# A change to a kernel

A Trainium2 kernel in Tile for eight cores. Each change is traced through the code before it is run; then its result is given, and at the end why.

## The reference

~~~python
import numpy as np
import jax
import jax.numpy as jnp
def _softmax(x, axis=-1):
    return jax.nn.softmax(x, axis=axis)
def _gelu(x):
    return jax.nn.gelu(x, approximate=True)
def _silu(x):
    return jax.nn.silu(x)
def _sigmoid(x):
    return jax.nn.sigmoid(x)
def _layernorm(x, axis=-1, eps=1e-05):
    m = jnp.mean(x, axis=axis, keepdims=True)
    v = jnp.var(x, axis=axis, keepdims=True)
    return (x - m) / jnp.sqrt(v + eps)
def _scatter_add(tgt, idx, src, axis=0):
    return tgt.at[idx].add(src)
def _segment_sum(src, seg, n):
    return jax.ops.segment_sum(src, seg, n)
kernel_name = 'mk_adaln_ffn_d1_seqx_r4_936328'
def setup_float32(seed: int=0):
    np.random.seed(seed)
    _w = jnp.asarray
    def _rec_inputs():
        import jax
        import jax.numpy as jnp
        _rk = jax.random.key(0)
        x = -1.394e-06 + 0.9999 * jax.random.normal(jax.random.fold_in(_rk, 1), (16, 256, 512), jnp.float32)
        _lenS = 256 - jax.random.randint(jax.random.fold_in(_rk, 7), (16,), 0, max(1, 256 // 4) + 1, jnp.int32)
        _lenS2 = 256 - jax.random.randint(jax.random.fold_in(_rk, 8), (16,), 0, max(1, 256 // 4) + 1, jnp.int32)
        cond_2048 = -0.00499425 + 1.0058 * jax.random.normal(jax.random.fold_in(_rk, 11), (16, 512), jnp.float32)
        return (x, cond_2048)
    x, cond_2048 = _rec_inputs()
    def _L0_cond_setup():
        import jax, jax.numpy as jnp
        import numpy as np
        B, T, D = (16, 128, 512)
        key = jax.random.key(0)
        k0, k1, k2, k3 = jax.random.split(key, 4)
        scale = 1.0 / np.sqrt(D)
        return {'initial_state': jax.random.normal(k0, (B, D), jnp.float32), 'inputs': jax.random.normal(k1, (B, T, D), jnp.float32), 'W_ih': jax.random.normal(k2, (D, 3 * D), jnp.float32) * scale, 'W_hh': jax.random.normal(k3, (D, 3 * D), jnp.float32) * scale, 'b_ih': jnp.zeros((3 * D,), jnp.float32), 'b_hh': jnp.zeros((3 * D,), jnp.float32)}
    _L0_cond_all = _L0_cond_setup()
    _L0_cond_in = {k: v for k, v in _L0_cond_all.items() if k in ('W_ih', 'W_hh', 'b_ih', 'b_hh')}
    del _L0_cond_all
    def _L0_ffn_setup():
        import jax, jax.numpy as jnp
        import numpy as np
        TOP_K = 2
        key = jax.random.key(0)
        ks = jax.random.split(key, 5)
        B, T, D, E, H = (4, 512, 512, 8, 352)
        s = 1.0 / np.sqrt(D)
        sh = 1.0 / np.sqrt(H)
        return {'x': jax.random.normal(ks[0], (B, T, D), dtype=jnp.float32), 'Wg': jax.random.normal(ks[1], (E, D), dtype=jnp.float32) * s, 'W1': jax.random.normal(ks[2], (E, H, D), dtype=jnp.float32) * s, 'W2': jax.random.normal(ks[3], (E, H, D), dtype=jnp.float32) * s, 'W3': jax.random.normal(ks[4], (E, D, H), dtype=jnp.float32) * sh}
    _L0_ffn_all = _L0_ffn_setup()
    _L0_ffn_in = {k: v for k, v in _L0_ffn_all.items() if k in ('Wg', 'W1', 'W2', 'W3')}
    del _L0_ffn_all
    return {'x': x, 'cond_2048': cond_2048, 'L0_cond_W_ih': _L0_cond_in['W_ih'], 'L0_cond_W_hh': _L0_cond_in['W_hh'], 'L0_cond_b_ih': _L0_cond_in['b_ih'], 'L0_cond_b_hh': _L0_cond_in['b_hh'], 'L0_ffn_Wg': _L0_ffn_in['Wg'], 'L0_ffn_W1': _L0_ffn_in['W1'], 'L0_ffn_W2': _L0_ffn_in['W2'], 'L0_ffn_W3': _L0_ffn_in['W3']}
def reference_float32(x, cond_2048, L0_cond_W_ih, L0_cond_W_hh, L0_cond_b_ih, L0_cond_b_hh, L0_ffn_Wg, L0_ffn_W1, L0_ffn_W2, L0_ffn_W3):
    import jax
    import jax.numpy as jnp
    def _L0_cond_ref(initial_state, inputs, W_ih, W_hh, b_ih, b_hh):
        import jax, jax.numpy as jnp
        import numpy as np
        B, T, D = (16, 128, 512)
        def cell(h, x):
            gi = x @ W_ih + b_ih
            gh = h @ W_hh + b_hh
            i_r, i_z, i_n = jnp.split(gi, 3, axis=-1)
            h_r, h_z, h_n = jnp.split(gh, 3, axis=-1)
            r = jax.nn.sigmoid(i_r + h_r)
            z = jax.nn.sigmoid(i_z + h_z)
            n = jnp.tanh(i_n + r * h_n)
            h_new = (1.0 - z) * n + z * h
            return (h_new, h_new)
        xs = jnp.swapaxes(inputs, 0, 1)
        _, hs = jax.lax.scan(cell, initial_state, xs)
        return jnp.swapaxes(hs, 0, 1)
    def _L0_ffn_ref(x, Wg, W1, W2, W3):
        import jax, jax.numpy as jnp
        import numpy as np
        TOP_K = 2
        E = Wg.shape[0]
        scores = jnp.einsum('btd,ed->bte', x, Wg)
        topk_s, topk_i = jax.lax.top_k(scores, TOP_K)
        probs = jax.nn.softmax(topk_s, axis=-1)
        onehot = (topk_i[..., None] == jnp.arange(E)).astype(x.dtype)
        w = jnp.einsum('btk,btke->bte', probs, onehot)
        y = jnp.zeros_like(x)
        for e in range(E):
            h = jax.nn.silu(jnp.einsum('btd,hd->bth', x, W1[e])) * jnp.einsum('btd,hd->bth', x, W2[e])
            y = y + w[..., e:e + 1] * jnp.einsum('bth,dh->btd', h, W3[e])
        return y
    x = x + _L0_ffn_ref(_L0_cond_ref(cond_2048, x, L0_cond_W_ih, L0_cond_W_hh, L0_cond_b_ih, L0_cond_b_hh), L0_ffn_Wg, L0_ffn_W1, L0_ffn_W2, L0_ffn_W3)
    return x
_drawn_inputs = setup_float32
def setup_float32(seed=0):
    import zlib
    import numpy as np
    out = dict(_drawn_inputs(seed))
    spreads = {'L0_cond_b_ih': (0.0, 0.1), 'L0_cond_b_hh': (0.0, 0.323)}
    factors = {'cond_2048': 3.616}
    for name, (base, spread) in spreads.items():
        noise = np.random.default_rng([zlib.crc32(name.encode()), seed]).standard_normal(out[name].shape)
        drawn = base * np.exp(spread * noise) if base else spread * noise
        out[name] = jnp.asarray(drawn.astype(out[name].dtype))
    for name, factor in factors.items():
        out[name] = (out[name] * factor).astype(out[name].dtype)
    return out
def setup_inputs():
    return {k: jnp.asarray(v).astype(jnp.bfloat16) for k, v in setup_float32(0).items()}
def reference(**inputs):
    out = reference_float32(**{k: v.astype(jnp.float32) for k, v in inputs.items()})
    return jax.tree.map(lambda v: v.astype(jnp.bfloat16), out)
~~~

## The kernel

This version passes the check below. Parts that the changes do not touch are left out, as marked.

~~~python
import concourse.bass as bass
import concourse.tile as tile
from concourse import mybir
from concourse.libnrt import PhysicalAddress, get_dma_mask_from_physical, logical_to_physical_core_id
from concourse.masks import make_identity
ACT = mybir.ActivationFunctionType
OP = mybir.AluOpType
F32 = mybir.dt.float32
BF = mybir.dt.bfloat16
L = 8
C = 32
NB = 2
NC = NB * C
PASSES = 3
M = L // 2
RING = 8
CAP = 256
TOL = 2.0 ** -14
def input_shard_spec():
    ax = ("core_a", "core_b", "hbm")
    return {"x": (ax, None, None), "cond_2048": (ax, None)}
def kernel(tc: tile.TileContext, ins: dict, outs: list) -> None:
# ... lines 23 to 28 left out
    NT = 24
    with tc.sbuf_pool(name="const", bufs=1) as cp, tc.sbuf_pool(name="work", bufs=2) as wp:
# ... lines 31 to 34 left out
        stage = cp.tile([128, 128], BF, name="stage")
# ... lines 36 to 40 left out
        xt = w3p.tile([128, 4, 512], BF, name="xt")
# ... lines 42 to 44 left out
        wih_s = w3p.tile([128, 4, 1536], BF, name="wih_s")
        whh_s = w3p.tile([128, 4, 1536], BF, name="whh_s")
# ... lines 47 to 51 left out
        def late(i):
            tc.add_manual_dep(i.ins, last.ins.name, mybir.DependencyInfo(mybir.DependencyClass.Sync, mybir.DependencyReason.DATA), reason="recurrent weights first")
        w1t = cp.tile([128, 4, 2848], BF, name="w1t")
        w2t = cp.tile([128, 4, 2848], BF, name="w2t")
        nc.gpsimd.memset(w1t[:, :, 2816:2848], 0.0)
        nc.gpsimd.memset(w2t[:, :, 2816:2848], 0.0)
        w3t = cp.tile([128, NT, 512], BF, name="w3t")
# ... lines 59 to 65 left out
        for k in range(4):
            t = w3s.tile([128, 8, 384], BF, name="w3n")
# ... lines 68 to 71 left out
        xres = cp.tile([128, 4, 512], BF, name="xres")
        xv = x[:, :, :].rearrange("b (c l) d -> (b c) l d", l=L)
        for lo in range(2):
            late(nc.sync.dma_start(out=xres[lo * 64:(lo + 1) * 64, :, :], in_=xv[:, lo:L:2, :]))
        ident = cp.tile([128, 128], BF, name="ident")
        make_identity(nc, ident[:])
        ones = cp.tile([128, 1], BF, name="ones")
        nc.vector.memset(ones[:], 1.0)
        iota8 = cp.tile([128, 8], F32, name="iota8")
        nc.gpsimd.iota(iota8[:], pattern=[[1, 8]], base=0, channel_multiplier=0,
                       allow_small_or_imprecise_dtypes=True)
        iota8e = cp.tile([128, 8], F32, name="iota8e")
        nc.gpsimd.iota(iota8e[:], pattern=[[CAP, 8]], base=0, channel_multiplier=0,
                       allow_small_or_imprecise_dtypes=True)
        iotac = cp.tile([128, 128], BF, name="iotac")
        nc.gpsimd.iota(iotac[:], pattern=[[1, 128]], base=0, channel_multiplier=0,
                       allow_small_or_imprecise_dtypes=True)
        iota16 = cp.tile([128, 128], BF, name="iota16")
        nc.gpsimd.iota(iota16[:], pattern=[[0, 8], [1, 16]], base=0, channel_multiplier=0,
                       allow_small_or_imprecise_dtypes=True)
        tok2 = cp.tile([128, 2], F32, name="tok2")
        nc.gpsimd.iota(tok2[:], pattern=[[256, 2]], base=0, channel_multiplier=2,
                       allow_small_or_imprecise_dtypes=True)
        allone = cp.tile([128, 128], BF, name="allone")
        nc.gpsimd.memset(allone[:], 1.0)
        before = cp.tile([128, 128], BF, name="before")
        nc.gpsimd.affine_select(out=before[:], in_=allone[:], compare_op=OP.is_gt, fill=0.0, base=0,
                                pattern=[[1, 128]], channel_multiplier=-1)
        pcol = cp.tile([128, 8], F32, name="pcol")
# ... lines 101 to 105 left out
        mod16 = cp.tile([128, 8, 16], F32, name="mod16")
        prow = cp.tile([128, 8, 16], F32, name="prow")
        nc.gpsimd.iota(mod16[:], pattern=[[0, 8], [1, 16]], base=0, channel_multiplier=0,
                       allow_small_or_imprecise_dtypes=True)
        pmod = cp.tile([128, 1], F32, name="pmod")
        nc.gpsimd.iota(pmod[:], pattern=[[0, 1]], base=0, channel_multiplier=1,
                       allow_small_or_imprecise_dtypes=True)
        pdiv = cp.tile([128, 8], F32, name="pdiv")
        psum16 = cp.tile([128, 1], F32, name="psum16")
        nc.vector.tensor_tensor(out=pdiv[:], in0=pcol[:], in1=iota8[:], op=OP.mult)
        nc.vector.tensor_reduce(out=psum16[:], in_=pdiv[:], axis=mybir.AxisListType.X, op=OP.add)
        nc.vector.scalar_tensor_tensor(out=pmod[:], in0=psum16[:], scalar=-16.0, in1=pmod[:], op0=OP.mult, op1=OP.add)
        nc.vector.tensor_scalar(out=prow[:], in0=mod16[:], scalar1=pmod[:], scalar2=None, op0=OP.is_equal)
        neg1 = cp.tile([128, 1], BF, name="neg1")
        nc.vector.memset(neg1[:], -1.0)
        hs4 = cp.tile([128, 512, 4], BF, name="hs4")
        hgr = [cp.tile([128, CAP + 1, 4], BF, name=f"hg{i}") for i in range(RING)]
        gidx = [cp.tile([128, 129], mybir.dt.uint16, name=f"gidx{i}") for i in range(2)]
        for t in gidx:
            nc.gpsimd.memset(t[:, 128:129], 0)
        pr = cp.tile([128, 2, 4], F32, name="pr")
        cidx = cp.tile([128, 4, 2, 8], mybir.dt.uint16, name="cidx")
        cnt = cp.tile([1, 18], mybir.dt.int32, name="cnt")
        mx = cp.tile([128, 4, 8], F32, name="mx")
        ix = cp.tile([128, 4, 8], mybir.dt.uint32, name="ix")
        s_all = [cp.tile([128, CAP], BF, name=f"s{i}") for i in range(3)]
        for t in s_all:
            nc.gpsimd.memset(t[:], 0.0)
        yv = [cp.tile([128, CAP, 8, 4], BF, name=f"yv{i}") for i in range(2)]
        for t in yv:
            nc.gpsimd.memset(t[:], 0.0)
        fin = cp.tile([128, 4, NB, C], BF, name="fin")
        hsx = [cp.tile([128, 4, NB, 34], BF, name=f"hsx{i}") for i in range(2)]
        for i in range(2):
            nc.vector.memset(hsx[i][:], 0.0)
        ha = cp.tile([128, 2, L, NC], BF, name="ha")
        hb = cp.tile([128, 2, L, NC], BF, name="hb")
        hh = [ha, hb]
        brz = cp.tile([128, 12], F32, name="brz")
        bhn = cp.tile([128, 4, NC], BF, name="bhn")
        wgt = cp.tile([128, 4, 8], BF, name="wgt")
        gi = w3p.tile([128, 12, L, NC], BF, name="gi")
        with tc.psum_pool(name="ps0", bufs=1) as ps0, tc.psum_pool(name="ps1", bufs=4) as ps1:
            stp = ps0.tile([128, 128], BF, name="stp")
# ... lines 150 to 157 left out
            for m in range(12):
                g = ps1.tile([128, 512], F32, name="g")
# ... lines 160 to 163 left out
                if m % 2:
                    nc.vector.tensor_scalar(out=gi[:, m], in0=src, scalar1=brz[:, m:m + 1], scalar2=None, op0=OP.add)
                else:
                    nc.scalar.activation(out=gi[:, m], in_=src, func=ACT.Identity, bias=brz[:, m:m + 1])
        def hs(k):
            return hh[k // 2][:, k % 2].rearrange("p l n -> p (l n)")
        pxg = tc.psum_pool(name="psx", bufs=1)
        px = pxg.__enter__()
        sm = px.tile([128, 512], F32, name="sm")
        lists = px.tile([128, 512], F32, name="lists")
        tht = lists[:].bitcast(BF).rearrange("p (c d) -> p c d", c=2)
        bank = [px.tile([128, 512], F32, name=f"bank{i}") for i in range(6)]
        for t in bank[0:3]:
            nc.vector.memset(t[:, CAP:2 * CAP], 0.0)
        gate = {(g, X): bank[i][:, 0:2 * NC].rearrange("p (m n) -> p m n", m=2)
                for i, (g, X) in enumerate((g, X) for g in "rnz" for X in range(2))}
        def score(j):
            cols = slice((j + 2) % 4 * 128, (j + 2) % 4 * 128 + 128)
            sc = sm[:, j * 8:(j + 1) * 8]
            for k in range(4):
                nc.tensor.matmul(sc, lhsT=hs(k)[:, cols], rhs=wgt[:, k, :], start=(k == 0), stop=(k == 3), skip_group_check=True)
            scs = wp.tile([128, 8], F32, name="scs")
            nc.vector.tensor_copy(out=scs[:], in_=sc)
            nc.vector.max(out=mx[:, j, :], in_=scs[:])
            nc.vector.max_index(out=ix[:, j, :], in_max=mx[:, j, :], in_values=scs[:])
        def spread(j, engs):
            for X in range(2):
                src = hh[X][:, :, (2 * j + M) % L:(2 * j + M) % L + 2, :].rearrange("p k l n -> p k (l n)")
                dst = hs4[:, j * 128:(j + 1) * 128, 2 * X:2 * X + 2].rearrange("p n k -> p k n")
                if engs[X] is nc.scalar:
                    nc.scalar.copy(out=dst, in_=src)
                else:
                    engs[X].tensor_copy(out=dst, in_=src)
        rt = {}
        def route1(hf, ve):
            js = slice(2 * hf, 2 * hf + 2)
            ixf = wp.tile([128, 2, 2], F32, name="ixf")
            ve.tensor_copy(out=ixf[:], in_=ix[:, js, 0:2].rearrange("p j c -> p c j"))
            oc = wp.tile([128, 2, 2, 8], F32, name="oc")
            nc.vector.tensor_tensor(out=oc[:].rearrange("p c j e -> p (c j) e"),
                             in0=ixf[:].rearrange("p c j -> p (c j)").unsqueeze(2).to_broadcast([128, 4, 8]),
                             in1=iota8[:].unsqueeze(1).to_broadcast([128, 4, 8]), op=OP.is_equal)
            oo = wp.tile([128, 2, 8], BF, name="oo")
            ve.tensor_tensor(out=oo[:], in0=oc[:, 0], in1=oc[:, 1], op=OP.add)
            rt[hf] = oc, oo
        def route2(hf, ve):
            js = slice(2 * hf, 2 * hf + 2)
            oc, oo = rt[hf]
            rp = sm[:, 32 + hf * 16:48 + hf * 16].rearrange("p (j e) -> p j e", e=8)
            nc.tensor.matmul(rp, lhsT=before[:], rhs=oo[:], start=True, stop=False, skip_group_check=True)
            nc.tensor.matmul(rp[:, 1, :], lhsT=allone[:], rhs=oo[:, 0, :], start=False, stop=True, skip_group_check=True)
            tot = sm[0:1, 64 + hf * 8:72 + hf * 8]
            for q in range(2):
                nc.tensor.matmul(tot, lhsT=ones[:], rhs=oo[:, q, :], start=(q == 0), stop=(q == 1), skip_group_check=True)
            at = wp.tile([128, 2, 8], F32, name="at")
            nc.vector.tensor_tensor(out=at[:], in0=rp, in1=iota8e[:].unsqueeze(1).to_broadcast([128, 2, 8]), op=OP.add)
            sl = wp.tile([128, 2, 2, 8], F32, name="sl")
            nc.vector.tensor_tensor(out=sl[:].rearrange("p c j e -> p c (j e)"), in0=oc[:].rearrange("p c j e -> p c (j e)"),
                             in1=at[:].rearrange("p j e -> p (j e)").unsqueeze(1).to_broadcast([128, 2, 16]), op=OP.mult)
            so = wp.tile([128, 2, 2], F32, name="so")
            nc.vector.tensor_reduce(out=so[:].rearrange("p j c -> p c j"), in_=sl[:], axis=mybir.AxisListType.X, op=OP.add)
            sof = so[:].rearrange("p j c -> p (j c)")
            hi0 = wp.tile([128, 4], F32, name="hi0")
            hi = wp.tile([128, 4], F32, name="hi")
            lo = wp.tile([128, 4], F32, name="lo")
            nc.vector.tensor_scalar(out=hi0[:], in0=sof, scalar1=1.0 / 16, scalar2=-15.0 / 32, op0=OP.mult, op1=OP.add)
            nc.vector.tensor_scalar(out=hi0[:], in0=hi0[:], scalar1=1.5 * 2.0 ** 23, scalar2=None, op0=OP.add)
            nc.vector.tensor_scalar(out=hi[:], in0=hi0[:], scalar1=-1.5 * 2.0 ** 23, scalar2=None, op0=OP.add)
            nc.vector.scalar_tensor_tensor(out=lo[:], in0=hi[:], scalar=-16.0, in1=sof, op0=OP.mult, op1=OP.add)
            rt[hf] = hi, lo, so, sof, tot
        def route2b(hf, ve):
            hi, lo, so, sof, tot = rt[hf]
            lh = wp.tile([128, 4, 128], BF, name="lh")
            hh_ = wp.tile([128, 4, 128], BF, name="hh_")
            for q in range(4):
                nc.vector.tensor_scalar(out=lh[:, q, :], in0=iota16[:], scalar1=lo[:, q:q + 1], scalar2=None, op0=OP.is_equal)
                nc.vector.tensor_scalar(out=hh_[:, q, :], in0=iotac[:], scalar1=hi[:, q:q + 1], scalar2=tok2[:, q // 2:q // 2 + 1],
                                 op0=OP.is_equal, op1=OP.mult)
            nc.vector.tensor_scalar(out=cnt[:, hf * 8:hf * 8 + 8], in0=tot, scalar1=1.0, scalar2=None, op0=OP.max)
            nc.vector.tensor_reduce(out=cnt[:, 16 + hf:17 + hf], in_=cnt[:, hf * 8:hf * 8 + 8], axis=mybir.AxisListType.X, op=OP.max)
            rt[hf] = hi, lo, so, sof, lh, hh_
        def route3(hf, ve):
            js = slice(2 * hf, 2 * hf + 2)
            hi, lo, so, sof, lh, hh_ = rt[hf]
            gl = lists[:, hf * 128:hf * 128 + 128]
            for q in range(4):
                nc.tensor.matmul(gl, lhsT=lh[:, q, :], rhs=hh_[:, q, :],
                                 start=(q == 0), stop=(q == 3), skip_group_check=True)
            nc.vector.tensor_copy(out=gidx[hf][:, 0:128], in_=gl)
        def route4(hf, ve):
            js = slice(2 * hf, 2 * hf + 2)
            hi, lo, so, sof, lh, hh_ = rt[hf]
            ef = wp.tile([128, 2, 2], F32, name="ef")
            ve.tensor_scalar(out=ef[:], in0=ix[:, js, 0:2], scalar1=1.0 - 8.0 * CAP, scalar2=None, op0=OP.mult)
            yo = wp.tile([128, 4], F32, name="yo")
            nc.vector.scalar_tensor_tensor(out=yo[:], in0=sof, scalar=8.0, in1=ef[:].rearrange("p j c -> p (j c)"), op0=OP.mult, op1=OP.add)
            sb = wp.tile([128, 4, 8], F32, name="sb")
            nc.vector.scalar_tensor_tensor(out=sb[:], in0=yo[:].unsqueeze(2).to_broadcast([128, 4, 8]),
                                    scalar=2.0, in1=pcol[:].unsqueeze(1).to_broadcast([128, 4, 8]),
                                    op0=OP.mult, op1=OP.mult)
            lst = sm[:, 80 + hf * 32:112 + hf * 32]
            nc.tensor.matmul(lst, lhsT=prow[:].rearrange("p a b -> p (a b)"), rhs=sb[:].rearrange("p a b -> p (a b)"),
                             start=True, stop=True, skip_group_check=True)
            nc.vector.tensor_copy(out=cidx[:, js].rearrange("p j c s -> p (j c s)"), in_=lst)
            dm = wp.tile([128, 2], F32, name="dm")
            ve.tensor_tensor(out=dm[:], in0=mx[:, js, 0], in1=mx[:, js, 1], op=OP.subtract)
            th = wp.tile([128, 2], F32, name="th")
            nc.scalar.activation(out=th[:], in_=dm[:], func=ACT.Tanh, scale=0.5)
            for c in range(2):
                ve.tensor_scalar(out=pr[:, c, js], in0=th[:], scalar1=0.5 - c, scalar2=0.5, op0=OP.mult, op1=OP.add)
        def gather(i):
            hf, e = divmod(i, 8)
            nc.gpsimd.indirect_copy(out=hgr[i % RING][:].rearrange("p n k -> p (n k)").bitcast(F32).rearrange("p (n k) -> p n k", k=2),
                                    data=hs4[:, hf * 256:hf * 256 + 256, :].rearrange("p n k -> p (n k)").bitcast(F32).rearrange("p (n k) -> p n k", k=2),
                                    idxs=gidx[hf][:, e * 16:e * 16 + 17], i_know_this_is_slow=True)
        why = "a count of at most CAP tokens, at least one after the max with 1"
        pn = [nc.tensor.shape_register(i) for i in range(16)]
        pg = [nc.tensor.shape_register(16 + i) for i in range(16)]
        an = [nc.scalar.shape_register(i) for i in range(16)]
        a2 = [nc.scalar.shape_register(16 + i) for i in range(8)]
        ay = [nc.scalar.shape_register(24 + i) for i in range(8)]
        cv = {}
        def counts(hf):
            _, v = nc.values_load_multi_w_load_instructions(
                cnt[0:1, hf * 8:hf * 8 + 8], engines=[mybir.EngineType.PE, mybir.EngineType.Activation], min_val=1, max_val=CAP,
                skip_runtime_bounds_check_because=why)
            nc.tensor.move_shape(pn[hf * 8:hf * 8 + 4], [[(1, c)] for c in v[0:4]])
            nc.tensor.move_shape(pg[hf * 8:hf * 8 + 4], [[(4, c)] for c in v[0:4]])
            nc.tensor.move_shape(pn[hf * 8 + 4:hf * 8 + 8], [[(1, c)] for c in v[4:8]])
            nc.tensor.move_shape(pg[hf * 8 + 4:hf * 8 + 8], [[(4, c)] for c in v[4:8]])
            for q in range(0, 8, 4):
                nc.scalar.move_shape(an[hf * 8 + q:hf * 8 + q + 4], [[(1, c)] for c in v[q:q + 4]])
            cv[hf] = v
        def counts2(hf):
            v = cv[hf]
            for q in range(0, 8, 4):
                nc.scalar.move_shape(a2[q:q + 4], [[(1, c), (CAP, 2)] for c in v[q:q + 4]])
                nc.scalar.move_shape(ay[q:q + 4], [[(32, c), (1, 2)] for c in v[q:q + 4]])
        if True:
            def one_step(prev, cur, l):
                with tc.manual_schedule(engines={mybir.EngineType.PE, mybir.EngineType.Activation, mybir.EngineType.DVE}):
                    step(prev, cur, l)
            def step(prev, cur, l):
                def hk(k):
                    if l == 0:
                        return prev[:, k, :, 1:33]
                    return hh[k // 2][:, k % 2, l - 1, :]
                def hold(X):
                    if l == 0:
                        return prev[:, 2 * X:2 * X + 2, :, 1:33]
                    return hh[X][:, :, l - 1, :].rearrange("p k (b c) -> p k b c", b=NB)
                def hnew(X):
                    if cur is fin:
                        return fin[:, 2 * X:2 * X + 2, :, :]
                    if l < L - 1:
                        return hh[X][:, :, l, :].rearrange("p k (b c) -> p k b c", b=NB)
                    return cur[:, 2 * X:2 * X + 2, :, 2:34]
                cell(hk, hold, hnew, lambda m: gi[:, m:m + 2, l, :])
            def cell(hk, hold, hnew, gin):
                ps = gate
                def inject(gname, X):
                    m0 = {"r": 0, "z": 4, "n": 8}[gname]
                    src = bhn[:, 2 * X:2 * X + 2, :] if gname == "n" else gin(m0 + 2 * X)
                    nc.tensor.matmul(ps[gname, X], lhsT=ident[:], rhs=src, start=True, stop=False, skip_group_check=True)
                def mm(gname, X, ks):
                    m0 = {"r": 0, "z": 4, "n": 8}[gname] + 2 * X
                    for mi in range(2):
                        for k in ks:
                            nc.tensor.matmul(ps[gname, X][:, mi, :],
                                             lhsT=whh_s[:, k, (m0 + mi) * 128:(m0 + mi + 1) * 128],
                                             rhs=hk(k), start=False, stop=False, skip_group_check=True)
                KA, KB, KK = (0, 1), (2, 3), (0, 1, 2, 3)
# ... lines 336 to 353 left out
                T = {}
                for X in range(2):
                    for nm in ("r", "z", "zc", "u", "n", "v", "w"):
                        T[nm, X] = wp.tile([128, 2, NC], BF, name=f"{nm}{X}")
                def sig(g, X, scale=1.0, dst=None):
                    nc.scalar.activation(out=T[dst or g, X][:], in_=ps[g, X], func=ACT.Sigmoid, scale=scale)
                def tanh(X):
                    nc.scalar.activation(out=T["n", X][:], in_=T["u", X][:], func=ACT.Tanh)
                def f4(a):
                    return a.rearrange("p k (b c) -> p k b c", b=NB)
                def umul(X):
                    nc.vector.tensor_tensor(out=T["u", X][:], in0=ps["n", X], in1=T["r", X][:], op=OP.mult)
                def uadd(X):
                    nc.vector.tensor_tensor(out=T["u", X][:], in0=T["u", X][:], in1=gin(8 + 2 * X), op=OP.add)
                def vmul(X):
                    nc.vector.tensor_tensor(out=f4(T["v", X][:]), in0=f4(T["z", X][:]), in1=hold(X), op=OP.mult)
                def wmul(X):
                    nc.vector.tensor_tensor(out=T["w", X][:], in0=T["zc", X][:], in1=T["n", X][:], op=OP.mult)
                def hadd(X):
                    nc.vector.tensor_tensor(out=hnew(X), in0=f4(T["v", X][:]), in1=f4(T["w", X][:]), op=OP.add)
# ... lines 374 to 391 left out
            def ends():
                for X in range(2):
                    nc.gpsimd.tensor_copy(out=hh[X][:, :, L - 1, :].rearrange("p k (b c) -> p k b c", b=NB),
                                          in_=hsx[0][:, 2 * X:2 * X + 2, :, 2:34])
            def differ(e0, e1, n):
                d = wp.tile([128, 4, NB, C], BF, name="d")
                d2 = wp.tile([128, 4, NB, C], BF, name="d2")
                q2 = wp.tile([128, 4, NB, C], BF, name="q2")
                chk = sm[0:1, 144:144 + n * NB].rearrange("p (b c) -> p b c", b=NB)
                for X in range(2):
                    ks = slice(2 * X, 2 * X + 2)
                    nc.vector.tensor_tensor(out=d[:, ks, :, 0:n], in0=e1(X), in1=e0(X), op=OP.subtract)
                    nc.vector.tensor_tensor(out=d2[:, ks, :, 0:n], in0=d[:, ks, :, 0:n], in1=d[:, ks, :, 0:n], op=OP.mult)
                    for k in range(2):
                        nc.scalar.activation(out=q2[:, 2 * X + k, :, 0:n], in_=e1(X)[:, k], func=ACT.Square, scale=TOL ** 0.5)
                for k in range(4):
                    nc.tensor.matmul(chk, lhsT=ones[:], rhs=d2[:, k, :, 0:n], start=(k == 0), stop=False, skip_group_check=True)
                    nc.tensor.matmul(chk, lhsT=neg1[:], rhs=q2[:, k, :, 0:n], start=False, stop=(k == 3), skip_group_check=True)
                cm = wp.tile([1, 1], F32, name="cm")
                nc.vector.tensor_reduce(out=cm[:], in_=chk, axis=mybir.AxisListType.XY, op=OP.max)
                nc.vector.tensor_scalar(out=ci[:], in0=cm[:], scalar1=0.0, scalar2=None, op0=OP.is_gt)
            warm = cp.tile([128, 1], F32, name="warm")
            nc.vector.memset(warm[:], 0.0)
            ci = cp.tile([1, 1], mybir.dt.int32, name="ci")
# ... lines 416 to 470 left out
        for X in range(2):
            nc.vector.tensor_copy(out=hh[X][:, :, M - 1, :].rearrange("p k (b c) -> p k b c", b=NB), in_=fin[:, 2 * X:2 * X + 2])
        w3sg.__exit__(None, None, None)
        w3g.__exit__(None, None, None)
        evg = tc.sbuf_pool(name="moe", bufs=1, reuse_waits="tile")
        evp = evg.__enter__()
        wq = tc.sbuf_pool(name="moew", bufs=3, reuse_waits="tile")
        mp = wq.__enter__()
        every = [evp.tile([128, 8, 512], BF, name=f"every{j}") for j in range(4)]
        if True:
            ccg = tc.collective(replica_groups=[list(range(8))], shared_outs=[t[:] for t in every], sems=4)
            cc = ccg.__enter__()
            ov = out[:, :, :].rearrange("(r b) (c l) d -> (b c) r l d", r=8, l=L)
            def send(j):
                for arm in tc.SwitchCoreId([mybir.EngineType.Pool, mybir.EngineType.SP], n=256):
                    rank = arm.logical % 8
                    first = arm.logical - rank
                    phys = [logical_to_physical_core_id(first + r, arm.pa.node_id) for r in range(8)]
                    if rank:
                        to = PhysicalAddress.from_phys(phys[0])
                        cc.remote_dma(every[j][:, rank, :], every[j][:, 0, :], remote_sem=cc.sems[j], local_sem=None,
                                      pid=to.pnc, routing_id=to.rid,
                                      dma_engine_mask=get_dma_mask_from_physical(arm.pa.phys, phys[0]))
                    else:
                        if j == 0:
                            cc.wait_entry_barrier(synchronizes=[every[0][:]])
                        got = sum(bin(get_dma_mask_from_physical(p, phys[0])).count("1") for p in phys[1:])
                        cc.wait_inc(cc.sems[j], got, acquire=[every[j][:]])
                        for lo in range(2):
                            nc.sync.dma_start(out=ov[:, :, (2 * j + M) % L + lo, :], in_=every[j][lo * 64:(lo + 1) * 64, :, :])
            hg, gs = {}, {}
            abt = [t[:].rearrange("p (w n) -> p w n", w=2) for t in bank[0:3]]
            gyt = [t[:].rearrange("p (w n) -> p w n", w=2) for t in bank[3:6]]
            turnc = [0]
            def gy():
                turnc[0] += 1
                return gyt[turnc[0] % 3]
            def up(i):
                hf, e = divmod(i, 8)
                gs[i] = mp.tile([128, 3, CAP], BF, name="gs")
                for t, h0 in enumerate((0, 128, 256)):
                    ab = abt[t]
                    for w, wt in enumerate((w1t, w2t)):
                        for k in range(4):
                            nc.tensor.matmul(ab[:, w, :].shape_from_register(pn[i]),
                                             lhsT=wt[:, k, e * 352 + h0:e * 352 + h0 + 128],
                                             rhs=hgr[i % RING][:, 0:CAP, k].shape_from_register(pg[i]),
                                             start=(k == 0), stop=(k == 3), skip_group_check=True)
                    st = s_all[t]
                    nc.scalar.activation(out=st[:, :].shape_from_register(an[i]),
                                         in_=ab[:, 0, :].shape_from_register(an[i]), func=ACT.Silu)
                    nc.vector.tensor_tensor(out=gs[i][:, t, :], in0=ab[:, 1, :], in1=st[:, :], op=OP.mult)
            def down(i):
                hf, e = divmod(i, 8)
                for m2 in range(2):
                    y = gy()
                    for mi in range(2):
                        m = 2 * m2 + mi
                        for t, h0 in enumerate((0, 128, 256)):
                            nc.tensor.matmul(y[:, mi, :].shape_from_register(pn[i]),
                                             lhsT=w3t[:, e * 3 + t, m * 128:(m + 1) * 128],
                                             rhs=gs[i][:, t, :].shape_from_register(pn[i]),
                                             start=(t == 0), stop=(t == 2), skip_group_check=True)
                    nc.scalar.activation(
                        out=yv[hf][:, :, e, 2 * m2:2 * m2 + 2].rearrange("p s k -> p k s").shape_from_register(ay[e]),
                        in_=y.shape_from_register(a2[e]), func=ACT.Copy)
            gts, tts = {}, {}
            def pick(hf):
                gt = mp.tile([128, 2, 2, 128, 4], BF, name="gt")
                gts[hf] = gt
                def read(n):
                    nc.gpsimd.indirect_copy(out=gt[:].rearrange("p a c n k -> p (a c n) k").bitcast(F32),
                                            data=yv[hf][:, 0:n].rearrange("p s e k -> p (s e) k").bitcast(F32),
                                            idxs=cidx[:, 2 * hf:2 * hf + 2].rearrange("p j c s -> p (j c s)"),
                                            i_know_this_is_slow=True)
                top = nc.values_load(cnt[0:1, 16 + hf:17 + hf], engines=[mybir.EngineType.Pool], min_val=1, max_val=CAP)
                with tc.If(top > 88) as cmp:
                    read(CAP)
                with cmp.Else():
                    read(88)
            def turn(j, tt):
                tts[j] = tt
                for c in range(2):
                    for k in range(4):
                        nc.tensor.transpose(tts[j][:, c, k * 128:(k + 1) * 128], gts[j // 2][:, j % 2, c, :, k], ident[:])
            def finish(j):
                tt = tts[j]
                a0 = mp.tile([128, 512], BF, name="a0")
                a1 = mp.tile([128, 512], BF, name="a1")
                nc.scalar.activation(out=a1[:], in_=tt[:, 1, :], func=ACT.Copy, scale=pr[:, 1, j:j + 1])
                nc.vector.scalar_tensor_tensor(out=a0[:], in0=tt[:, 0, :], scalar=pr[:, 0, j:j + 1], in1=xres[:, (j + 2) % 4, :],
                                               op0=OP.mult, op1=OP.add)
                nc.vector.tensor_tensor(out=every[j][:, 0, :], in0=a0[:], in1=a1[:], op=OP.add)
                send(j)
            for i in range(4, 8):
                gather(i)
            for i in range(17):
                if i < 16:
                    up(i)
                if i >= 1:
                    down(i - 1)
                if i == 0:
                    score(3)
                    spread(3, (nc.scalar, nc.vector))
                    route1(1, nc.vector)
                    route2(1, nc.vector)
                    route2b(1, nc.vector)
                if i == 1:
                    route3(1, nc.vector)
                if i == 2:
                    route4(1, nc.vector)
                    for q in range(8, 11):
                        gather(q)
                if 2 < i < 8:
                    gather(i + 8)
                if i == 6:
                    counts(1)
                if i == 8:
                    counts2(1)
                if i == 12:
                    pick(0)
                if i in (14, 15):
                    turn(i - 14, tht)
                    finish(i - 14)
            pick(1)
            tail = bank[3][:].bitcast(BF).rearrange("p (c d) -> p c d", c=2)
            turn(2, tht)
            turn(3, tail)
            finish(2)
            finish(3)
            ccg.__exit__(None, None, None)
        pxg.__exit__(None, None, None)
        wq.__exit__(None, None, None)
        evg.__exit__(None, None, None)
~~~

## The check

Each version is built for the chip and then run in the instruction-level simulator with its race detector on. The run must end, and the outputs must be finite and agree with the reference within bounds. A version can fail by a data race, a semaphore race, a deadlock, NaN or inf, wrong values, a read of memory that it has not written, or a refusal by the build. The simulator fills memory that was never written with NaN and refuses most reads of bytes that still belong to an earlier tile. Tile gives a tile its slot at its first write; tiles of one tag take their slots in the order in which the code first writes them, while other ready work may be reordered; a deadlock over slots is found when the kernel is built.

## Change 1, to the kernel above

~~~diff
--- before.py
+++ after.py
@@ -14,6 +14,7 @@
 PASSES = 3
 M = L // 2
 RING = 8
+EA = 5
 CAP = 256
 TOL = 2.0 ** -14
 def input_shard_spec():
@@ -124,16 +125,19 @@
         for t in gidx:
             nc.gpsimd.memset(t[:, 128:129], 0)
         pr = cp.tile([128, 2, 4], F32, name="pr")
-        cidx = cp.tile([128, 4, 2, 8], mybir.dt.uint16, name="cidx")
-        cnt = cp.tile([1, 18], mybir.dt.int32, name="cnt")
+        cidx = [cp.tile([128, 2, 2, 8], mybir.dt.uint16, name=f"cidx{i}") for i in range(3)]
+        cnt = cp.tile([1, 16], mybir.dt.int32, name="cnt")
         mx = cp.tile([128, 4, 8], F32, name="mx")
         ix = cp.tile([128, 4, 8], mybir.dt.uint32, name="ix")
         s_all = [cp.tile([128, CAP], BF, name=f"s{i}") for i in range(3)]
         for t in s_all:
             nc.gpsimd.memset(t[:], 0.0)
-        yv = [cp.tile([128, CAP, 8, 4], BF, name=f"yv{i}") for i in range(2)]
+        parts = [(0, 0, 8), (1, 0, EA), (1, EA, 8)]
+        yv = [cp.tile([128, 1 + CAP * (e1 - e0), 4], BF, name=f"yv{i}") for i, (_, e0, e1) in enumerate(parts)]
         for t in yv:
             nc.gpsimd.memset(t[:], 0.0)
+        negid = cp.tile([128, 128], BF, name="negid")
+        nc.vector.tensor_scalar(out=negid[:], in0=ident[:], scalar1=-1.0, scalar2=None, op0=OP.mult)
         fin = cp.tile([128, 4, NB, C], BF, name="fin")
         hsx = [cp.tile([128, 4, NB, 34], BF, name=f"hsx{i}") for i in range(2)]
         for i in range(2):
@@ -171,7 +175,6 @@
         px = pxg.__enter__()
         sm = px.tile([128, 512], F32, name="sm")
         lists = px.tile([128, 512], F32, name="lists")
-        tht = lists[:].bitcast(BF).rearrange("p (c d) -> p c d", c=2)
         bank = [px.tile([128, 512], F32, name=f"bank{i}") for i in range(6)]
         for t in bank[0:3]:
             nc.vector.memset(t[:, CAP:2 * CAP], 0.0)
@@ -240,7 +243,6 @@
                 nc.vector.tensor_scalar(out=hh_[:, q, :], in0=iotac[:], scalar1=hi[:, q:q + 1], scalar2=tok2[:, q // 2:q // 2 + 1],
                                  op0=OP.is_equal, op1=OP.mult)
             nc.vector.tensor_scalar(out=cnt[:, hf * 8:hf * 8 + 8], in0=tot, scalar1=1.0, scalar2=None, op0=OP.max)
-            nc.vector.tensor_reduce(out=cnt[:, 16 + hf:17 + hf], in_=cnt[:, hf * 8:hf * 8 + 8], axis=mybir.AxisListType.X, op=OP.max)
             rt[hf] = hi, lo, so, sof, lh, hh_
         def route3(hf, ve):
             js = slice(2 * hf, 2 * hf + 2)
@@ -253,24 +255,30 @@
         def route4(hf, ve):
             js = slice(2 * hf, 2 * hf + 2)
             hi, lo, so, sof, lh, hh_ = rt[hf]
-            ef = wp.tile([128, 2, 2], F32, name="ef")
-            ve.tensor_scalar(out=ef[:], in0=ix[:, js, 0:2], scalar1=1.0 - 8.0 * CAP, scalar2=None, op0=OP.mult)
-            yo = wp.tile([128, 4], F32, name="yo")
-            nc.vector.scalar_tensor_tensor(out=yo[:], in0=sof, scalar=8.0, in1=ef[:].rearrange("p j c -> p (j c)"), op0=OP.mult, op1=OP.add)
-            sb = wp.tile([128, 4, 8], F32, name="sb")
-            nc.vector.scalar_tensor_tensor(out=sb[:], in0=yo[:].unsqueeze(2).to_broadcast([128, 4, 8]),
-                                    scalar=2.0, in1=pcol[:].unsqueeze(1).to_broadcast([128, 4, 8]),
-                                    op0=OP.mult, op1=OP.mult)
-            lst = sm[:, 80 + hf * 32:112 + hf * 32]
-            nc.tensor.matmul(lst, lhsT=prow[:].rearrange("p a b -> p (a b)"), rhs=sb[:].rearrange("p a b -> p (a b)"),
-                             start=True, stop=True, skip_group_check=True)
-            nc.vector.tensor_copy(out=cidx[:, js].rearrange("p j c s -> p (j c s)"), in_=lst)
+            for w, (h, e0, e1) in enumerate(parts):
+                if h != hf:
+                    continue
+                yo = wp.tile([128, 4], F32, name="yo")
+                ve.tensor_scalar(out=yo[:], in0=sof, scalar1=1.0 - CAP * e0, scalar2=None, op0=OP.add)
+                if e1 - e0 < 8:
+                    inside = wp.tile([128, 4], F32, name="inside")
+                    nc.vector.tensor_scalar(out=inside[:], in0=sof, scalar1=CAP * (e0 or e1) - 0.5, scalar2=None,
+                                            op0=OP.is_gt if e0 else OP.is_lt)
+                    ve.tensor_tensor(out=yo[:], in0=yo[:], in1=inside[:], op=OP.mult)
+                sb = wp.tile([128, 4, 8], F32, name="sb")
+                nc.vector.scalar_tensor_tensor(out=sb[:], in0=yo[:].unsqueeze(2).to_broadcast([128, 4, 8]),
+                                               scalar=2.0, in1=pcol[:].unsqueeze(1).to_broadcast([128, 4, 8]),
+                                               op0=OP.mult, op1=OP.mult)
+                lst = sm[:, 80 + w * 32:112 + w * 32]
+                nc.tensor.matmul(lst, lhsT=prow[:].rearrange("p a b -> p (a b)"), rhs=sb[:].rearrange("p a b -> p (a b)"),
+                                 start=True, stop=True, skip_group_check=True)
+                nc.vector.tensor_copy(out=cidx[w][:].rearrange("p j c s -> p (j c s)"), in_=lst)
             dm = wp.tile([128, 2], F32, name="dm")
-            ve.tensor_tensor(out=dm[:], in0=mx[:, js, 0], in1=mx[:, js, 1], op=OP.subtract)
+            ve.tensor_tensor(out=dm[:], in0=mx[:, js, 1], in1=mx[:, js, 0], op=OP.subtract)
             th = wp.tile([128, 2], F32, name="th")
             nc.scalar.activation(out=th[:], in_=dm[:], func=ACT.Tanh, scale=0.5)
             for c in range(2):
-                ve.tensor_scalar(out=pr[:, c, js], in0=th[:], scalar1=0.5 - c, scalar2=0.5, op0=OP.mult, op1=OP.add)
+                ve.tensor_scalar(out=pr[:, c, js], in0=th[:], scalar1=c - 0.5, scalar2=0.5, op0=OP.mult, op1=OP.add)
         def gather(i):
             hf, e = divmod(i, 8)
             nc.gpsimd.indirect_copy(out=hgr[i % RING][:].rearrange("p n k -> p (n k)").bitcast(F32).rearrange("p (n k) -> p n k", k=2),
@@ -298,7 +306,7 @@
             v = cv[hf]
             for q in range(0, 8, 4):
                 nc.scalar.move_shape(a2[q:q + 4], [[(1, c), (CAP, 2)] for c in v[q:q + 4]])
-                nc.scalar.move_shape(ay[q:q + 4], [[(32, c), (1, 2)] for c in v[q:q + 4]])
+                nc.scalar.move_shape(ay[q:q + 4], [[(4, c), (1, 2)] for c in v[q:q + 4]])
         if True:
             def one_step(prev, cur, l):
                 with tc.manual_schedule(engines={mybir.EngineType.PE, mybir.EngineType.Activation, mybir.EngineType.DVE}):
@@ -397,7 +405,7 @@
                 d = wp.tile([128, 4, NB, C], BF, name="d")
                 d2 = wp.tile([128, 4, NB, C], BF, name="d2")
                 q2 = wp.tile([128, 4, NB, C], BF, name="q2")
-                chk = sm[0:1, 144:144 + n * NB].rearrange("p (b c) -> p b c", b=NB)
+                chk = sm[0:1, 256:256 + n * NB].rearrange("p (b c) -> p b c", b=NB)
                 for X in range(2):
                     ks = slice(2 * X, 2 * X + 2)
                     nc.vector.tensor_tensor(out=d[:, ks, :, 0:n], in0=e1(X), in1=e0(X), op=OP.subtract)
@@ -481,23 +489,24 @@
             ccg = tc.collective(replica_groups=[list(range(8))], shared_outs=[t[:] for t in every], sems=4)
             cc = ccg.__enter__()
             ov = out[:, :, :].rearrange("(r b) (c l) d -> (b c) r l d", r=8, l=L)
-            def send(j):
+            def send(js):
                 for arm in tc.SwitchCoreId([mybir.EngineType.Pool, mybir.EngineType.SP], n=256):
                     rank = arm.logical % 8
                     first = arm.logical - rank
                     phys = [logical_to_physical_core_id(first + r, arm.pa.node_id) for r in range(8)]
-                    if rank:
-                        to = PhysicalAddress.from_phys(phys[0])
-                        cc.remote_dma(every[j][:, rank, :], every[j][:, 0, :], remote_sem=cc.sems[j], local_sem=None,
-                                      pid=to.pnc, routing_id=to.rid,
-                                      dma_engine_mask=get_dma_mask_from_physical(arm.pa.phys, phys[0]))
-                    else:
-                        if j == 0:
-                            cc.wait_entry_barrier(synchronizes=[every[0][:]])
-                        got = sum(bin(get_dma_mask_from_physical(p, phys[0])).count("1") for p in phys[1:])
-                        cc.wait_inc(cc.sems[j], got, acquire=[every[j][:]])
-                        for lo in range(2):
-                            nc.sync.dma_start(out=ov[:, :, (2 * j + M) % L + lo, :], in_=every[j][lo * 64:(lo + 1) * 64, :, :])
+                    for j in js:
+                        if rank:
+                            to = PhysicalAddress.from_phys(phys[0])
+                            cc.remote_dma(every[j][:, rank, :], every[j][:, 0, :], remote_sem=cc.sems[j], local_sem=None,
+                                          pid=to.pnc, routing_id=to.rid,
+                                          dma_engine_mask=get_dma_mask_from_physical(arm.pa.phys, phys[0]))
+                        else:
+                            if j == 0:
+                                cc.wait_entry_barrier(synchronizes=[every[0][:]])
+                            got = sum(bin(get_dma_mask_from_physical(p, phys[0])).count("1") for p in phys[1:])
+                            cc.wait_inc(cc.sems[j], got, acquire=[every[j][:]])
+                            for lo in range(2):
+                                nc.sync.dma_start(out=ov[:, :, (2 * j + M) % L + lo, :], in_=every[j][lo * 64:(lo + 1) * 64, :, :])
             hg, gs = {}, {}
             abt = [t[:].rearrange("p (w n) -> p w n", w=2) for t in bank[0:3]]
             gyt = [t[:].rearrange("p (w n) -> p w n", w=2) for t in bank[3:6]]
@@ -505,6 +514,9 @@
             def gy():
                 turnc[0] += 1
                 return gyt[turnc[0] % 3]
+            def place(hf, e):
+                w, e0 = [(w, e0) for w, (h, e0, e1) in enumerate(parts) if h == hf and e0 <= e < e1][0]
+                return yv[w][:, 1 + (e - e0) * CAP:1 + (e - e0 + 1) * CAP]
             def up(i):
                 hf, e = divmod(i, 8)
                 gs[i] = mp.tile([128, 3, CAP], BF, name="gs")
@@ -532,36 +544,43 @@
                                              rhs=gs[i][:, t, :].shape_from_register(pn[i]),
                                              start=(t == 0), stop=(t == 2), skip_group_check=True)
                     nc.scalar.activation(
-                        out=yv[hf][:, :, e, 2 * m2:2 * m2 + 2].rearrange("p s k -> p k s").shape_from_register(ay[e]),
+                        out=place(hf, e)[:, :, 2 * m2:2 * m2 + 2].rearrange("p s k -> p k s").shape_from_register(ay[e]),
                         in_=y.shape_from_register(a2[e]), func=ACT.Copy)
-            gts, tts = {}, {}
-            def pick(hf):
-                gt = mp.tile([128, 2, 2, 128, 4], BF, name="gt")
-                gts[hf] = gt
-                def read(n):
-                    nc.gpsimd.indirect_copy(out=gt[:].rearrange("p a c n k -> p (a c n) k").bitcast(F32),
-                                            data=yv[hf][:, 0:n].rearrange("p s e k -> p (s e) k").bitcast(F32),
-                                            idxs=cidx[:, 2 * hf:2 * hf + 2].rearrange("p j c s -> p (j c s)"),
-                                            i_know_this_is_slow=True)
-                top = nc.values_load(cnt[0:1, 16 + hf:17 + hf], engines=[mybir.EngineType.Pool], min_val=1, max_val=CAP)
-                with tc.If(top > 88) as cmp:
-                    read(CAP)
-                with cmp.Else():
-                    read(88)
-            def turn(j, tt):
-                tts[j] = tt
-                for c in range(2):
-                    for k in range(4):
-                        nc.tensor.transpose(tts[j][:, c, k * 128:(k + 1) * 128], gts[j // 2][:, j % 2, c, :, k], ident[:])
-            def finish(j):
-                tt = tts[j]
-                a0 = mp.tile([128, 512], BF, name="a0")
-                a1 = mp.tile([128, 512], BF, name="a1")
-                nc.scalar.activation(out=a1[:], in_=tt[:, 1, :], func=ACT.Copy, scale=pr[:, 1, j:j + 1])
-                nc.vector.scalar_tensor_tensor(out=a0[:], in0=tt[:, 0, :], scalar=pr[:, 0, j:j + 1], in1=xres[:, (j + 2) % 4, :],
-                                               op0=OP.mult, op1=OP.add)
-                nc.vector.tensor_tensor(out=every[j][:, 0, :], in0=a0[:], in1=a1[:], op=OP.add)
-                send(j)
+            gts = {}
+            def pick(w):
+                gts[w] = mp.tile([128, 2, 2, 128, 4], BF, name="gt")
+                nc.gpsimd.indirect_copy(out=gts[w][:].rearrange("p a c n k -> p (a c n) k").bitcast(F32),
+                                        data=yv[w][:].bitcast(F32), idxs=cidx[w][:].rearrange("p j c s -> p (j c s)"),
+                                        i_know_this_is_slow=True)
+            def merge(j, w, a, b, dif, first=True):
+                if first and dif:
+                    nc.tensor.matmul(b[:], lhsT=ident[:], rhs=xres[:, (j + 2) % 4, :], start=True, stop=False, skip_group_check=True)
+                for k in range(4):
+                    blk = slice(k * 128, (k + 1) * 128)
+                    y0, y1 = (gts[w][:, j % 2, c, :, k] for c in range(2))
+                    if dif:
+                        nc.tensor.matmul(a[:, blk], lhsT=y0, rhs=negid[:], start=first and k == 0, stop=False, skip_group_check=True)
+                        nc.tensor.matmul(b[:, blk], lhsT=y0, rhs=ident[:], start=False, stop=False, skip_group_check=True)
+                        nc.tensor.matmul(a[:, blk], lhsT=y1, rhs=ident[:], start=False, stop=False, skip_group_check=True)
+                    else:
+                        nc.tensor.matmul(a[:, blk], lhsT=y0, rhs=ident[:], start=first and k == 0, stop=False, skip_group_check=True)
+                        nc.tensor.matmul(b[:, blk], lhsT=y1, rhs=ident[:], start=first and k == 0, stop=False, skip_group_check=True)
+            def finish(j, a, b, how):
+                o = every[j][:, 0, :]
+                t0 = mp.tile([128, 512], BF, name="t0")
+                t1 = mp.tile([128, 512], BF, name="t1")
+                p0, p1 = pr[:, 0, j:j + 1], pr[:, 1, j:j + 1]
+                if how == "sep":
+                    nc.scalar.activation(out=t1[:], in_=b[:], func=ACT.Copy, scale=p1)
+                    nc.vector.scalar_tensor_tensor(out=t0[:], in0=a[:], scalar=p0, in1=xres[:, (j + 2) % 4, :], op0=OP.mult, op1=OP.add)
+                    nc.vector.tensor_tensor(out=o, in0=t0[:], in1=t1[:], op=OP.add)
+                    return
+                nc.scalar.copy(out=t0[:], in_=b[:])
+                if how == "act":
+                    nc.scalar.activation(out=t1[:], in_=a[:], func=ACT.Copy, scale=p1)
+                    nc.vector.tensor_tensor(out=o, in0=t0[:], in1=t1[:], op=OP.add)
+                else:
+                    nc.vector.scalar_tensor_tensor(out=o, in0=a[:], scalar=p1, in1=t0[:], op0=OP.mult, op1=OP.add)
             for i in range(4, 8):
                 gather(i)
             for i in range(17):
@@ -571,33 +590,42 @@
                     down(i - 1)
                 if i == 0:
                     score(3)
-                    spread(3, (nc.scalar, nc.vector))
+                    spread(3, (nc.vector, nc.vector))
                     route1(1, nc.vector)
+                if i == 1:
                     route2(1, nc.vector)
+                if i == 2:
                     route2b(1, nc.vector)
-                if i == 1:
+                if i == 3:
                     route3(1, nc.vector)
-                if i == 2:
+                    for q in range(8, 12):
+                        gather(q)
+                if 3 < i < 8:
+                    gather(i + 8)
+                if i == 5:
                     route4(1, nc.vector)
-                    for q in range(8, 11):
-                        gather(q)
-                if 2 < i < 8:
-                    gather(i + 8)
                 if i == 6:
                     counts(1)
                 if i == 8:
                     counts2(1)
-                if i == 12:
+                if i == 9:
                     pick(0)
-                if i in (14, 15):
-                    turn(i - 14, tht)
-                    finish(i - 14)
-            pick(1)
-            tail = bank[3][:].bitcast(BF).rearrange("p (c d) -> p c d", c=2)
-            turn(2, tht)
-            turn(3, tail)
-            finish(2)
-            finish(3)
+                if i in (12, 13):
+                    merge(i - 12, 0, lists, sm, True)
+                    finish(i - 12, lists, sm, "act")
+                if i == 13:
+                    pick(1)
+                    send((0, 1))
+                if i == 16:
+                    merge(2, 1, lists, sm, False)
+                    merge(3, 1, bank[0], bank[1], True)
+            pick(2)
+            with tc.manual_schedule(engines={mybir.EngineType.PE, mybir.EngineType.Activation, mybir.EngineType.DVE}):
+                merge(2, 2, lists, sm, False, False)
+                merge(3, 2, bank[0], bank[1], True, False)
+                finish(2, lists, sm, "sep")
+                finish(3, bank[0], bank[1], "dif")
+            send((2, 3))
             ccg.__exit__(None, None, None)
         pxg.__exit__(None, None, None)
         wq.__exit__(None, None, None)
~~~

### Trace

1. Hunks in the diff's order.
 - `EA = 5` is a new constant.
 - `cidx` becomes three tiles [128,2,2,8], and `cnt` shrinks to 16 columns. `parts` is (0,0,8), (1,0,5), (1,5,8), and the three `yv` tiles are [128, 1+CAP*n, 4]. `negid` is new.
 - `tht` goes, and so does the max into `cnt[16+hf]`.
 - `route4` builds one index list per part in `sm` at `80 + w * 32`, and the sign of `dm` and of the `pr` scale flips.
 - The `ay` stride goes from 32 to 4, and `chk` moves to column 256.
 - `send` takes a list, and `place` is new.
 - `pick` loses its `If`. `turn` becomes `merge` (matmuls into `lists`, `sm`, `bank[0]`, `bank[1]`), and `finish` has three forms with tags `t0`, `t1`.
 - The routing steps and picks move in the loop, and the tail runs in a manual schedule.

2. Names and first writers. `negid` reads `ident`, which `make_identity(nc, ident[:])` fills earlier in the code, so the source is written. `cidx[0]` needs `route4(0)`, whose call is in left-out lines; the function writes it when `h == hf`. `cnt[:, 16..17]` has no printed reader left, since the `values_load` went with the `If`. `tht` likewise has no printed reader.

3. Do the indices match the new layout? `iota8e` steps by CAP, so `sof` = 256e + rank. Part 0 gives `yo` = sof + 1. `place` starts at `1 + (e - e0) * CAP`, so expert 3, rank 7 lands at 1+768+7 = 776 and `yo` is 776. In part 1 the factor is `CAP * (e0 or e1) - 0.5` = 1279.5 with is_lt: sof 1279 is kept as 1280, sof 1280 becomes 0. Part 2 takes is_gt 1279.5 with offset 1-1280: sof 1280 gives 1, sof 2047 gives 768. `yv[2]` has 769 entries, so the last is in bounds. Doubled for 4-byte words, the largest index is 4096 in part 0, and the data holds 4098 words. Entry 0 is never written by `place` and stays zero from the memset, so a token outside a part reads zero.

4. Do `down`'s writes follow the 4-element entries? `ay` is [(4,c),(1,2)]: c slots at step 4, then two k at step 1, on `"p s k -> p k s"` of a tile whose s step is 4. `a2` still reads c columns and CAP to the next half. `counts2(1)` comes at i=8 after `down(7)`, and `down(8)` comes at i=9, so the reused registers change between halves.

5. Are all experts of a part written before its pick? `pick(0)` at i=9: `down(0..7)` were issued by i=8. `pick(1)` at i=13 follows `down(12)`, which is hf 1, e 4; with EA = 5 that is the last of the part. `pick(2)` follows the loop and `down(15)`. The reads are whole-tile and tracked, so each pick waits for the activations. `gt` has three slots and three picks.

6. Is the larger gather legal? Each has 512 indices and a [128,512,2] fp32 output, as before. The part 0 source is 2049*8 = 16392 bytes per partition against 16384 in the old full read. The Trainium skill does not say what source size this gather accepts. This stays open as a small risk.

7. Moved routing. At i=0 score, spread and `route1`; i=1 `route2`; i=2 `route2b`; i=3 `route3` then gathers 8 to 11; i=5 `route4`; i=6 `counts`. `rt[1]` passes (oc, oo), then five values, then six; each unpack matches. Gathers 8..11 write rings 0..3, and `up(3)` is issued earlier in the same trip; i=4 to 7 gather 12..15 into rings 4..7 after `up(4..7)`. `up(8)` at i=8 has its gather from i=3 and counts from i=6. The middle trip and the last agree.

8. PSUM columns in `sm`: scores 0–31, `rp` 32–63, `tot` 64–79, lists now 80–175. Old `chk` at 144 would meet w=2 at 144–175; the new 256 start, with n at most 32, ends at 320.

9. Written bits in `merge`. The Trainium skill's PSUM page states that a first matmul clears the bits of the whole 2 KiB bank on the quadrants written, and that a later one without the flag overwrites where the bit is clear and adds where it is set. For dif, `b` starts with a 512-column `xres` matmul, then y0 adds. In `a`, k=0 clears the bank and writes block 0, y1 adds; k=1 finds clear bits, overwrites with -y0, then adds y1. For sep each of the two banks clears once at k=0. The second part passes `first=False`, and all four blocks have set bits, so it adds.
   Does anything start a group in those banks meanwhile? After i=16 `lists` and `sm` have no other writer; `bank[0]` and `bank[1]` last served `up(15)`, and `down(15)` uses `bank[3:6]`. The group holds.

10. Arithmetic. `dm` = s1 - s0; `pr` for c=1 is 0.5 + 0.5·tanh(dm/2), the second probability, and c=0 its complement. dif gives xres + y0 + p1(y1 - y0), equal to xres + p0·y0 + p1·y1. sep keeps the old form. Since either choice reads zero in the part where it does not lie, the sum over parts is right even when the two choices fall in different parts.

11. Operands. Every merge matmul has bf16 inputs and fp32 output of at most one bank; `gts` columns at step 4 were already stationary data in the transposes' form. `scalar_tensor_tensor` has one PSUM tensor input and SBUF for the other, which the PSUM page permits. In `finish` the scale is a [128,1] fp32 pointer, and PSUM is read by ACT and DVE only.

12. Hang? `t0` and `t1` have three slots; the fourth use waits for `finish(0)`, issued long before. In the manual block PE waits on `pick(2)` on Pool, which waits on ACT's `down(15)`, issued before the block; nothing there waits on the block. `send((0, 1))` on rank 0 waits on peers' sems 0 and 1, and the peers' sends follow their own `finish`. `send((2, 3))` uses two other semaphores, each with its own `got`. The entry barrier still precedes the first wait. No cycle appears in the printed lines.

13. Space. Const gains 96 bytes in `yv` (24 before each tile is padded to 32), 256 in `negid`, about 64 in `cidx`; `t0`/`t1` replace `a0`/`a1` at equal size, and `inside` replaces `ef`. The total cannot be formed.

14. Weighing. No printed line gives a fault. The riskiest new access is the accumulation held open in four banks across `pick(2)`; `start=first and k == 0` with the bank's other uses finished closes it. What remains is the 8 extra bytes of gather source, the two-slice send, and space. The forecast is a pass.

Verdict before the run: it passes the check (chance of passing: 80 in 100).

### Result

The version passed the check.

## Why change 1 passed

A near version gave wrong values:

~~~text
AssertionError: relative error 1.782957e-01 > 2e-2
assert 0.17829570334823583 < 0.02
~~~

From that version to this one:

~~~diff
--- before.py
+++ after.py
@@ -560,10 +560,10 @@
                     y0, y1 = (gts[w][:, j % 2, c, :, k] for c in range(2))
                     if dif:
-                        nc.tensor.matmul(a[:, blk], lhsT=y0, rhs=negid[:], start=first, stop=False, skip_group_check=True)
+                        nc.tensor.matmul(a[:, blk], lhsT=y0, rhs=negid[:], start=first and k == 0, stop=False, skip_group_check=True)
                         nc.tensor.matmul(b[:, blk], lhsT=y0, rhs=ident[:], start=False, stop=False, skip_group_check=True)
                         nc.tensor.matmul(a[:, blk], lhsT=y1, rhs=ident[:], start=False, stop=False, skip_group_check=True)
                     else:
-                        nc.tensor.matmul(a[:, blk], lhsT=y0, rhs=ident[:], start=first, stop=False, skip_group_check=True)
-                        nc.tensor.matmul(b[:, blk], lhsT=y1, rhs=ident[:], start=first, stop=False, skip_group_check=True)
+                        nc.tensor.matmul(a[:, blk], lhsT=y0, rhs=ident[:], start=first and k == 0, stop=False, skip_group_check=True)
+                        nc.tensor.matmul(b[:, blk], lhsT=y1, rhs=ident[:], start=first and k == 0, stop=False, skip_group_check=True)
             def finish(j, a, b, how):
                 o = every[j][:, 0, :]
~~~

The riskiest place is the accumulation that stays open between `merge(2, 1, lists, sm, False)` or `merge(3, 1, bank[0], bank[1], True)` and the part-2 merges, which pass `first=False`. The rule comes from the Trainium skill's PSUM page: a starting matmul clears the written bits of its whole 2 KiB bank on the quadrants it writes. A later non-starting matmul adds where the bit is set and overwrites where it is clear.

With `start=first and k == 0`, each bank is cleared once. All four 128-column blocks then end with set bits, so part 2 adds to part 1.

The near version has `start=first`, so k = 1, 2 and 3 clear the bank again. After part 1 only block 3 is marked. In part 2, blocks 0 to 2 are overwritten and part 1's values are lost, in both banks for j=2 and in `a` for j=3. There `b` is safe, since its only start is the `xres` matmul. The merges for j=0 and 1 have one part, and each block is finished before the next clear, so they survive. The values stay finite, which fits the relative error of 1.782957e-01. Only these start flags differ between the two versions; the message names no tile.

Part boundaries also hold: an index outside its part becomes 0, an entry left zero by the memset.

On a chip. No chip run of this version is shown, and a pass in the simulator leaves that open.

The trace in hindsight. Step 9 decided it, and its account of set and clear bits is right. One step is false. Step 12: "`t0` and `t1` have three slots; the fourth use waits for `finish(0)`" holds for `t0` only. `finish(3)` takes "dif" and never writes `t1`, so that tag has three uses. Step 12's `send((0, 1))` on rank 0 "waits" only through the output DMAs that read `every[j]`, because `wait_inc` itself executes nothing.

The result settles the doubts of steps 6, 13 and 14 for the build and simulator: the 16392-byte gather source, the space and the two-slice send. Step 2 rested on the left-out `route4(0)` call.

To carry over. When a PSUM sum built block by block in one bank, on the same quadrants, is continued by a later pass without a start, check that no matmul there after the sum's first one starts. A start on each block's first matmul is harmless within one pass if each block is finished before the next start, but it clears the earlier blocks' bits, so the later pass overwrites them.
